# A change to a kernel

A Trainium2 kernel in raw Bass. Each change is traced through the code before it is run; then its result is given, and at the end why.

## The inputs

From the reference program:

~~~python
kernel_name = 'mk_recurrent_d1_jaxref_r2_96d178'
~~~

The reference program's inputs, by name, type and shape:

~~~text
L0_attn_x: float32 [8, 1024, 512]
L0_attn_local_qkv_w: float32 [512, 384]
L0_attn_sparse_qkv_w: float32 [512, 384]
L0_attn_memory_bank: float32 [64, 128]
L0_attn_memory_proj_w: float32 [512, 128]
L0_attn_mem_out_w: float32 [256, 128]
L0_attn_mem_out_b: float32 [128]
L0_attn_pred_in_w: float32 [512, 128]
L0_attn_pred_in_b: float32 [128]
L0_attn_pred1_w: float32 [128, 256]
L0_attn_pred1_b: float32 [256]
L0_attn_pred2_w: float32 [256, 128]
L0_attn_pred2_b: float32 [128]
L0_attn_warboss_w: float32 [512, 512]
L0_attn_warboss_b: float32 [512]
L0_ffn_w1: float32 [512, 2048]
L0_ffn_b1: float32 [2048]
L0_ffn_w2: float32 [2048, 512]
L0_ffn_b2: float32 [512]
~~~

## The kernel

This version passes the check below. Parts that the changes do not touch are left out, as marked.

~~~python
from contextlib import ExitStack
from dataclasses import dataclass
import concourse.bass as bass
from concourse import mybir
F32 = mybir.dt.float32
F32R = mybir.dt.float32r
I32 = mybir.dt.int32
ALU = mybir.AluOpType
ACT = mybir.ActivationFunctionType
AX_X = mybir.AxisListType.X
P = 128
B, S, D = 8, 1024, 512
HD, MEM = 128, 64
WIDTH = 2048
KT = D // P
HALF = 512
TILES = S // P
HTILES = HALF // P
CH = WIDTH // P
TOPK = max(1, int(S * 0.1))
ROUNDS = (TOPK + 7) // 8
ROUNDS_S = (TOPK // 2 + 7) // 8
STEPS = 2 + (2 * ROUNDS - 1) + (2 * ROUNDS_S - 1) + 2
SCALE = HD ** -0.5
EPS = 1e-5
LOWEST, HIGHEST = -3.0e38, 3.0e38
RSQRT_SEED = float(0x5F3759DF)
NEWTON = 3
WARM = 60
MP, PI, QL, QS, KL, KS, VL, VS = range(8)
JOBS = ["mp", "pi", "ql", "ms", "p1a", "p1b", "qs", "kl", "wt", "ks", "p2",
        "tr0", "tr1", "tr2", "tr3", "mo", "v01", "v23"]
FIRST_JOBS = ["mp", "pi", "ql", "ms", "p1a", "p1b", "qs", "kl", "ks", "v01", "wt", "tr0", "p2", "tr1", "mo", "tr2",
              "tr3", "v23"]
BANKS = 6
HALVES = 2 * B
LAST = HALVES - 1
U_KS, U_KL, U_VL, U_VS = 0, 2, 4, 6
T_QL, T_QS, T_MEM, T_PRED = range(4)
def jobs(n):
    return FIRST_JOBS if n == 0 else JOBS
ORDER = [(n, name) for n in range(HALVES) for name in jobs(n) if n < LAST or name[:2] != "tr"]
PLACE = {job: KT + i for i, job in enumerate(ORDER)}
OF_PLACE = {p: job for job, p in PLACE.items()}
def product(nc, out, w_hi, w_lo, x_hi, x_lo, first, last):
    nc.tensor.matmul(out, w_hi, x_hi, start=first, stop=False)
    nc.tensor.matmul(out, w_hi, x_lo, start=False, stop=False)
    return nc.tensor.matmul(out, w_lo, x_hi, start=False, stop=last)
def build(nc, x, w, out):
    xnT_d = nc.dram_tensor("xnT_scratch", [2 * B, P, KT, 2, HALF], F32)
    kv_d = nc.dram_tensor("kv_scratch", [B, P, 8, 2, HALF], F32)
    tile_d = nc.dram_tensor("tile_scratch", [B * TILES, P, 2, 4, P], F32)
    ffn_d = nc.dram_tensor("ffn_scratch", [CH, P, 2, 2, D], F32)
    with ExitStack() as outer:
        def sb(name, shape, dt):
            return outer.enter_context(nc.sbuf_tensor(name, shape, dt))
        def sem(name):
            return outer.enter_context(nc.semaphore(name))
        ident = sb("ident", [P, P], F32)
        ww_hi = sb("ww_hi", [P, KT, D], F32R)
        with nc.sbuf_tensor("ww_raw", [P, KT, D], F32) as ww_raw:
# ... lines 62 to 68 left out
        with nc.sbuf_tensor("ffn", [P, 2, 2, D], F32R) as ffn:
            pass
        shared = Shared(
# ... lines 72 to 74 left out
            scores=outer.enter_context(nc.psum_tensor("scores", [P, S], F32)),
# ... lines 76 to 81 left out
        first = stage1(nc, outer, x, w, xnT_d, kv_d, tile_d, ffn_d, shared)
# ... lines 83 to 85 left out
            def _(sp):
                first.sync(sp)
                second.sync(sp)
            @block.gpsimd
            def _(pool):
                first.gpsimd(pool)
                second.gpsimd(pool)
            @block.scalar
            def _(act):
                first.scalar(act)
                second.scalar(act)
            @block.vector
            def _(dve):
                first.vector(dve)
                second.vector(dve)
            @block.tensor
            def _(pe):
                first.tensor(pe)
                second.tensor(pe)
# ... lines 105 to 112 left out
class Shared:
# ... lines 114 to 134 left out
    kv_st: object
    tiles_st: object
    ks_first: object
    kl_first: object
# ... lines 139 to 156 left out
    def sc(self):
        return self.early[:, 0, :]
    def larger(self):
        return self.early[:, 1, 0:S // 2]
    def smaller(self):
        return self.early[:, 1, S // 2:S]
    def prob(self, i):
        return self.early[:, 2 + i, :]
    def top_l(self):
        return self.ranks[:, 0:8 * ROUNDS]
    def top_s(self):
        return self.ranks[:, 104:105 + 8 * ROUNDS_S]
    def ranked(self):
        return self.ranks[:, 168:169 + 8 * ROUNDS_S]
    def scalars(self):
        kth, nms, mxl, nml = (self.ranks[:, 232:233], self.ranks[:, 234:236], self.ranks[:, 236:237],
                              self.ranks[:, 238:239])
        return kth, nms, mxl, nml, self.ranks[:, 240:242], self.ranks[:, 242:244]
HI, LOW = 0, 1
W1, W2 = 0, 1
def stage1(nc, outer, x, w, xnT_d, kv_d, tile_d, ffn_d, shared):
# ... lines 178 to 180 left out
    scores = shared.scores
    kv_st, tiles_st = shared.kv_st, shared.tiles_st
    XP, PIN, WT = range(3)
    LO = ["xp", "pin", "gelu", "wt"]
    LOW_OF = {"mp": "xp", "pi": "pin", "wt": "wt"}
    KV_SLOT = {"ks": 0, "kl": 1}
    SM_LOADS, BIAS_LOADS = 4, 5
    MIXING_AT, MIXING_BEHIND = (2, 3, 4, 5), "v23"
    FFN_AT = {True: "ks", False: "qs"}
    CONSTS = 3
    with ExitStack() as ctx:
        def sb(name, shape, dt):
            return ctx.enter_context(nc.sbuf_tensor(name, shape, dt))
        def sem(name):
            return outer.enter_context(nc.semaphore(name))
        kv_out = sb("kv_out", [P, 4, 2, HALF], F32R)
        tiles_out = sb("tiles_out", [P, HTILES, 2, 4, P], F32R)
        wp_hi = sb("wp_hi", [P, KT, 8 * P], F32R)
        wp_lo = sb("wp_lo", [P, KT, 8 * P], F32R)
# ... lines 200 to 215 left out
        we = sb("we", [P, HTILES, 2, MEM], F32)
        wp = tiles_out[:, :, :, :, :].rearrange("p t i s n -> p t (i s n)").bitcast(F32)
        ffn = shared.ffn
        small = shared.small
# ... lines 220 to 226 left out
        ps = ctx.enter_context(nc.psum_tensor("ps1", [P, BANKS, 512], F32))
        mp_in = sem("mp_in")
        w_in = [sem(f"w_in{k}") for k in range(KT)]
        ww_in = sem("ww_in")
        sm_in = sem("sm_in")
        bias_in = sem("bias_in")
        rows_in = sem("rows_in")
        ffn_in = sem("ffn_in")
        ffn_h = sem("ffn_h")
        ffn_l = sem("ffn_l")
        ffn_st = sem("ffn_st")
        kv_l = sem("kv1_l")
        tiles_l = sem("tiles_l")
        consts = sem("consts")
        w_h = sem("w_h")
        w_split = sem("w_split")
        sm_split = sem("sm_split")
        bkT_ps = sem("bkT_ps")
        bkT_out = sem("bkT_out")
        bkT_split = sem("bkT_split")
        bm_ps = sem("bm_ps")
        bm_out = sem("bm_out")
        bm_split = sem("bm_split")
        x_in = sem("x_in")
        x0_in = [sem(f"x0_in{t}") for t in range(HTILES)]
# ... lines 252 to 267 left out
        def done(n, name):
            return PLACE[n, name] + 1
        def bank(n, name):
            return PLACE[n, name] % BANKS
        def bank_free(n, name):
            p = PLACE[n, name]
            return p - BANKS + 1 if p >= BANKS else None
        def lo(n, name):
            return n * len(LO) + LO.index(name) + 1
        def first(n):
            return n == 0
        def sync(sp):
# ... lines 280 to 290 left out
            def column(name):
                return w[name].rearrange("(p a) -> p a", a=1)
# ... lines 293 to 305 left out
            sp.dma_start(half_bias[:, :], w["warboss_b"].partition_broadcast(P)).then_inc(rows_in, 16)
            sp.dma_start(shared.ww_raw[:, :, :], w["warboss_w"].rearrange("(k p) n -> p k n", p=P)).then_inc(ww_in, 16)
            def load_ffn(chunk):
                raw = ffn[:, :, LOW, :].bitcast(F32)
                sp.dma_start(raw[:, W1, :].rearrange("p (k n) -> p k n", n=P),
                             w["w1"].rearrange("(k p) n -> p k n", p=P)[:, :, bass.ds(chunk * P, P)])\
                    .then_inc(ffn_in, 16)
                sp.dma_start(raw[:, W2, :], w["w2"].rearrange("(c p) n -> p c n", p=P)
                             [:, bass.ds(chunk, 1), :].rearrange("p c n -> p (c n)")).then_inc(ffn_in, 16)
            load_ffn(0)
            def first_tile():
                sp.wait_ge(kv_st, 32 * (LAST - 2))
                sp.wait_ge(tiles_st, 16 * (LAST - 2))
                sp.dma_start(shared.tl0[:, :, :, :].bitcast(F32).rearrange("p i s n -> p (i s n)"),
                             tile_d[0, :, :, :, :].rearrange("p i s n -> p (i s n)")).then_inc(shared.tl0_first, 16)
                sp.dma_start(shared.ks[:, :, :, :].bitcast(F32).rearrange("p u s n -> p (u s n)"),
                             kv_d[0, :, U_KS:U_KS + 2, :, :].rearrange("p u s n -> p (u s n)"))\
                    .then_inc(shared.ks_first, 16)
            def first_local():
                sp.dma_start(shared.kl[:, :, :, :].bitcast(F32).rearrange("p u s n -> p (u s n)"),
                             kv_d[0, :, U_KL:U_KL + 2, :, :].rearrange("p u s n -> p (u s n)"))\
                    .then_inc(shared.kl_first, 16)
            def first_slot():
                sp.wait_ge(job_done, done(LAST - 1, "v23"))
                sp.wait_ge(xnT_st, 16 * LAST)
                sp.dma_start(xnT[:, 0, :, :, :].bitcast(F32).rearrange("p k s n -> p (k s n)"),
                             xnT_d[0, :, :, :, :].rearrange("p k s n -> p (k s n)")).then_inc(shared.xnT_first, 16)
                sp.dma_start(shared.tl1[:, :, :, :].bitcast(F32).rearrange("p i s n -> p (i s n)"),
                             tile_d[1, :, :, :, :].rearrange("p i s n -> p (i s n)")).then_inc(shared.tl1_first, 16)
                sp.dma_start(shared.w10[:, :, :].bitcast(F32).rearrange("p s n -> p (s n)"),
                             ffn_d[0, :, W1, :, :].rearrange("p s n -> p (s n)")).then_inc(shared.w10_first, 16)
                sp.dma_start(shared.w12[:, :, :].bitcast(F32).rearrange("p s n -> p (s n)"),
                             ffn_d[2, :, W1, :, :].rearrange("p s n -> p (s n)")).then_inc(shared.w12_first, 16)
            def first_ffn():
                for to, of, ready in ((shared.w11[:, :, :], ffn_d[1, :, W1, :, :], shared.w11_first),
                                      (shared.w20[:, :, :], ffn_d[0, :, W2, :, :], shared.w20_first)):
                    sp.dma_start(to.bitcast(F32).rearrange("p s n -> p (s n)"),
                                 of.rearrange("p s n -> p (s n)")).then_inc(ready, 16)
            def steps(b):
                for hh in range(2):
                    n = 2 * b + hh
                    def load_half():
                        sp.wait_ge(xn_ready, n + 2)
                        sp.dma_start(xin[:, :, :],
                                     x[bass.ds(b + 1, 1), hh * HALF:(hh + 1) * HALF, :]
                                     .rearrange("a (t p) d -> p (a t) d", p=P)).then_inc(x_in, 16)
                    if n < LAST - 1:
                        load_half()
                    if n == LAST:
                        first_slot()
                    sp.wait_ge(xlo_ready, KT * (n + 1))
                    sp.dma_start(xnT_d[bass.ds(n, 1), :, :, :, :].rearrange("a p k s n -> p (a k s) n"),
                                 xnT[:, hh, :, :, :].bitcast(F32).rearrange("p k s n -> p (k s) n")).then_inc(xnT_st, 16)
                    def store_kv(first_slot):
                        own = slice(first_slot, first_slot + 2)
                        sp.dma_start(kv_d[bass.ds(b, 1), :, :, :, :]
                                     .rearrange("a p (u h) s n -> p (a u) h (s n)", h=2)[:, own, hh, :],
                                     kv_out[:, own, :, :].bitcast(F32).rearrange("p u s n -> p u (s n)")).then_inc(kv_st, 16)
                    if n == LAST - 2:
                        first_tile()
                    if n == LAST - 1:
                        first_local()
                    def store_ffn():
                        sp.wait_ge(ffn_l, n + 1)
                        sp.dma_start(ffn_d[bass.ds(n, 1), :, :, :, :].rearrange("a p i s n -> p (a i s n)"),
                                     ffn[:, :, :, :].bitcast(F32).rearrange("p i s n -> p (i s n)")).then_inc(ffn_st, 16)
                    if not first(n):
                        store_ffn()
                    sp.wait_ge(kv_l, 4 * n + 2)
                    store_kv(0)
                    def store_tiles():
                        sp.wait_ge(tiles_l, 4 * n + 4)
                        sp.dma_start(tile_d[bass.ds(n * HTILES, HTILES), :, :, :, :]
                                     .rearrange("t p i s n -> p t (i s n)"),
                                     tiles_out[:, :, :, :, :].bitcast(F32).rearrange("p t i s n -> p t (i s n)"))\
                            .then_inc(tiles_st, 16)
                    if first(n):
                        store_ffn()
                        store_tiles()
                    sp.wait_ge(ffn_st, 16 * n + 16)
                    if n < LAST:
                        load_ffn(n + 1)
                    else:
                        first_ffn()
                    if not first(n):
                        store_tiles()
                    sp.wait_ge(kv_l, 4 * n + 4)
                    store_kv(2)
            for b in range(B):
                steps(b)
            sp.wait_ge(xnT_st, 16 * 2 * B)
        def gpsimd(pool):
            pool.memset(sm[MEM:P, 6, :], 0.0).then_inc(consts, 1)
            pool.wait_ge(consts, 1)
            pool.memset(ident[:, :], 0.0).then_inc(consts, 1)
            pool.wait_ge(consts, 2)
            pool.affine_select(out=ident[:, :], in_=ident[:, :], compare_op=ALU.not_equal, fill=1.0,
                               base=0, pattern=[[-1, P]], channel_multiplier=1).then_inc(consts, 1)
            def left(value, hi, ready):
                pool.tensor_tensor(value, value.bitcast(F32), hi.bitcast(F32), ALU.subtract).then_inc(ready, 1)
            def steps(b):
                for hh in range(2):
                    n = 2 * b + hh
                    slots = {"ql": T_QL, "qs": T_QS, "kl": "kl", "ks": "ks", "p2": T_PRED, "mo": T_MEM,
                             "v01": 0, "v23": 1}
                    for name in (name for name in jobs(n) if name in slots):
                        slot = slots[name]
                        pool.wait_ge(bank_read, done(n, name))
                        if name in ("kl", "ks"):
                            left(kv_out[:, KV_SLOT[name], LOW, :], kv_out[:, KV_SLOT[name], HI, :], kv_l)
                        elif name in ("v01", "v23"):
                            c = slice(2 * P * slot, 2 * P * (slot + 1))
                            left(kv_out[:, 2:4, LOW, c], kv_out[:, 2:4, HI, c], kv_l)
                        else:
                            left(tiles_out[:, :, LOW, slot, :], tiles_out[:, :, HI, slot, :], tiles_l)
                        if name == FFN_AT[first(n)]:
                            pool.wait_ge(ffn_h, n + 1)
                            left(ffn[:, :, LOW, :], ffn[:, :, HI, :], ffn_l)
            for b in range(B):
                steps(b)
        def scalar(act):
            def weights(k):
                act.wait_ge(w_in[k], 32)
                nc.scalar.activation(wp_hi[:, k, 2 * P:8 * P], wp[:, k, 2 * P:8 * P], ACT.Copy).then_inc(w_h, 1)
            def tokens(k):
                act.wait_ge(job_done, k + 1)
                nc.scalar.activation(xnT[:, 0, k, HI, :], ps[:, k, :], ACT.Copy).then_inc(bank_read, 1)
            for t in (1, 3):
                act.dma_start(xin[:, t, :], x[0, t * P:(t + 1) * P, :]).then_inc(x0_in[t], 16)
# ... lines 435 to 443 left out
            def steps(b):
                for hh in range(2):
                    n = 2 * b + hh
                    for name in jobs(n):
# ... lines 448 to 459 left out
                            for t in range(HTILES):
                                last = nc.scalar.activation(we[:, t, 0, :], mscore[:, t, :], ACT.Exp,
                                                            bias=nmx[:, t:t + 1], accum_out=esum[:, t:t + 1])
                        elif name in ("p1a", "p1b"):
                            c = int(name == "p1b")
                            last = nc.scalar.activation(gelu[:, c, :], src, ACT.Gelu, bias=b_p1[:, c:c + 1])
                        elif name in ("ql", "qs", "p2", "mo"):
                            if name == "ql":
                                if first(n):
                                    act.wait_ge(w_first, 1)
                                    act.wait_ge(w_split, 5)
                                else:
                                    act.wait_ge(tiles_st, 16 * n)
                            slot = {"ql": T_QL, "qs": T_QS, "p2": T_PRED, "mo": T_MEM}[name]
                            value = tiles_out[:, :, LOW, slot, :].bitcast(F32)
                            high = tiles_out[:, :, HI, slot, :]
                            src = src.rearrange("p (t n) -> p t n", n=P)
                            if name in ("p2", "mo"):
                                bias = b_p2 if name == "p2" else b_mo
                                nc.scalar.activation(value, src, ACT.Identity, bias=bias[:, :])
                                last = nc.scalar.activation(high, src, ACT.Identity, bias=bias[:, :])
                            else:
                                nc.scalar.activation(value, src, ACT.Copy)
                                last = nc.scalar.activation(high, src, ACT.Copy)
                        elif name in ("kl", "ks"):
                            if name == "kl":
                                if not first(n):
                                    act.wait_ge(kv_st, 32 * n)
                            nc.scalar.activation(kv_out[:, KV_SLOT[name], LOW, :].bitcast(F32), src, ACT.Copy)
                            last = nc.scalar.activation(kv_out[:, KV_SLOT[name], HI, :], src, ACT.Copy)
                        elif name in ("v01", "v23"):
                            c = slice(2 * P * int(name == "v23"), 2 * P * int(name == "v23") + 2 * P)
                            src = src.rearrange("p (t h n) -> p t h n", t=2, h=2)
                            nc.scalar.activation(kv_out[:, 2:4, LOW, c].bitcast(F32)
                                                 .rearrange("p h (t n) -> p t h n", n=P), src, ACT.Copy)
                            last = nc.scalar.activation(kv_out[:, 2:4, HI, c]
                                                        .rearrange("p h (t n) -> p t h n", n=P), src, ACT.Copy)
                        else:
                            k = int(name[2])
                            if k == 0:
                                act.wait_ge(xlo_ready, KT * (n + 1))
                                if not first(n):
                                    act.wait_ge(xnT_st, 16 * n)
                            last = nc.scalar.activation(xnT[:, 1 - hh, k, HI, :], src, ACT.Copy)
                        last.then_inc(bank_read, 1)
                        if (n, name) == (0, "mp"):
# ... lines 506 to 514 left out
                        if name == MIXING_BEHIND and n in MIXING_AT:
                            k = MIXING_AT.index(n)
                            act.wait_ge(ww_in, 16)
                            nc.scalar.activation(ww_hi[:, k, :], shared.ww_raw[:, k, :], ACT.Copy).then_inc(ww_h, 1)
                        if (n, name) == (LAST - 1, "qs"):
                            act.wait_ge(shared.ss_done, 1)
                            nc.scalar.activation(shared.sc(), scores[:, :], ACT.Copy, scale=SCALE)\
                                .then_inc(shared.sc_ready, 1)
                        if (n, name) == (LAST, "pi"):
                            act.wait_ge(shared.nml_ready, 1)
                            nc.scalar.activation(shared.prob(0), scores[:, :], ACT.Exp, bias=nml[:, :], scale=SCALE,
                                                 accum_out=sums[:, 0:1]).then_inc(shared.el_ready, 1)
                            act.wait_ge(shared.nms_ready, 1)
                            nc.scalar.activation(shared.prob(1), shared.sc(), ACT.Exp, bias=nms[:, 0:1])\
                                .then_inc(shared.es_ready, 1)
                        if (n, name) == (LAST, "mo"):
                            act.wait_ge(shared.invl_ready, 1)
                            nc.scalar.activation(shared.prob(0), shared.prob(0), ACT.Copy, scale=inv[:, 0:1])\
                                .then_inc(shared.pl_ready, 1)
                        if name == FFN_AT[first(n)]:
                            act.wait_ge(ffn_in, 32 * n + 32)
                            nc.scalar.activation(ffn[:, :, HI, :], ffn[:, :, LOW, :].bitcast(F32), ACT.Copy)\
                                .then_inc(ffn_h, 1)
            for b in range(B):
                steps(b)
        def vector(dve):
            def subtract(out, value, hi):
                return nc.vector.tensor_tensor(out, value, hi.bitcast(F32), ALU.subtract)
            def layer_norm_parts(n):
                if not first(n):
                    nc.vector.sem_clear(ln_step)
                if not first(n):
                    dve.wait_ge(x_in, 16 * n)
                step = [0]
                def link(ins):
                    ins.then_inc(ln_step, 1)
                    step[0] = step[0] + 1
                    dve.wait_ge(ln_step, step[0])
# ... lines 553 to 577 left out
            def layer_norm(n):
                for _ in layer_norm_parts(n):
                    pass
# ... lines 581 to 586 left out
            for k in range(KT):
                dve.wait_ge(bank_read, k + 1)
                subtract(xnT[:, 0, k, LOW, :], ps[:, k, :], xnT[:, 0, k, HI, :])\
                    .then_inc(xlo_ready, 1)
            def low_weights(m, size):
                c = slice(m * P, (m + size) * P)
                subtract(wp_lo[:, :, c], wp[:, :, c], wp_hi[:, :, c]).then_inc(w_split, 1)
            dve.wait_ge(w_h, 1 + KT)
            low_weights(QL, 1)
            low_weights(QS, 1)
            def small_weights():
                dve.wait_ge(sm_in, 16 * SM_LOADS)
                dve.wait_ge(consts, CONSTS)
                nc.vector.tensor_copy(sm_hi[:, :, :], sm[:, 0:6, :]).then_inc(sm_split, 1)
                dve.wait_ge(sm_split, 1)
                subtract(sm_lo[:, :, :], sm[:, 0:6, :], sm_hi[:, :, :]).then_inc(sm_split, 1)
            top_l, top_s, ranked = shared.top_l(), shared.top_s(), shared.ranked()
            larger, smaller, step = shared.larger(), shared.smaller(), shared.step
            def first_search():
                done = [1]
                def count(ins):
                    ins.then_inc(step, 1)
                    done[0] += 1
                    return done[0]
# ... lines 611 to 616 left out
                for r in range(ROUNDS):
                    own = slice(8 * r, 8 * r + 8)
                    dve.wait_ge(step, l_step)
                    l_step = count(nc.vector.max(top_l[:, own], larger[:, :]))
                    if r < ROUNDS_S:
                        own_s = slice(1 + 8 * r, 9 + 8 * r)
                        dve.wait_ge(step, s_step)
                        s_step = count(nc.vector.max(top_s[:, own_s], smaller[:, :]))
                    if r < ROUNDS - 1:
                        dve.wait_ge(step, l_step)
                        l_step = count(nc.vector.match_replace(larger[:, :], top_l[:, own], larger[:, :], LOWEST))
                    if r < ROUNDS_S - 1:
                        dve.wait_ge(step, s_step)
# ... lines 630 to 643 left out
            def steps(b):
                for hh in range(2):
# ... lines 646 to 660 left out
                    if n in parts:
                        next(parts[n])
                    if n == LAST:
                        dve.wait_ge(shared.sl_done, 1)
                        nc.vector.tensor_reduce(mxl[:, :], scores[:, :], AX_X, ALU.max).then_inc(shared.nml_step, 1)
# ... lines 666 to 669 left out
                    part = ps[:, bank(n, "ms"), :].rearrange("p (t i m) -> p t i m", i=2, m=MEM)
                    nc.vector.tensor_copy(mscore[:, :, :], part[:, :, 1, :]).then_inc(ms_step, 1)
                    dve.wait_ge(ms_step, 2 * n + 1)
                    nc.vector.tensor_tensor(mscore[:, :, :], mscore[:, :, :], part[:, :, 0, :], ALU.add)\
# ... lines 674 to 712 left out
                    for k in range(KT):
                        dve.wait_ge(bank_read, done(n, f"tr{k}"))
                        subtract(xnT[:, 1 - hh, k, LOW, :], ps[:, bank(n, f"tr{k}"), :],
                                 xnT[:, 1 - hh, k, HI, :]).then_inc(xlo_ready, 1)
                    if first(n):
                        dve.wait_ge(rows_in, 16 * 2)
# ... lines 719 to 730 left out
        def tensor(pe):
            def transposes(k, bk):
                for t in range(HTILES):
                    last = nc.tensor.transpose(ps[:, bk, t * P:(t + 1) * P], xn[:, t, k * P:(k + 1) * P],
                                               ident[:, :])
                return last
# ... lines 737 to 739 left out
            def first_transposes(t, k):
                return nc.tensor.transpose(ps[:, k, t * P:(t + 1) * P], xn[:, t, k * P:(k + 1) * P], ident[:, :])
# ... lines 742 to 769 left out
            def bank_projection():
                pe.wait_ge(bkT_split, 1)
                pe.wait_ge(sm_split, 2)
                product(nc, scores[:, 0:P], bkT_s[:, 0, :, :], bkT_s[:, 1, :, :], sm_hi[:, 1, :],
                        sm_lo[:, 1, :], True, True).then_inc(bm_ps, 1)
            def first_scores(slot, keys, ready):
                tl0 = shared.tl0
                for j in range(2):
                    last = product(nc, scores[:, j * 512:(j + 1) * 512], tl0[:, HI, slot, :], tl0[:, LOW, slot, :],
                                   keys[:, j, HI, :], keys[:, j, LOW, :], True, True)
                last.then_inc(ready, 1)
# ... lines 781 to 871 left out
def stage2(nc, outer, x, xnT_d, kv_d, tile_d, ffn_d, shared, out):
# ... lines 873 to 875 left out
    HC = CH // HTILES
    BC = 2 * CH
    W1_RING, W2_RING, TL_RING = 2, 4, 4
    kv_st, tiles_st = shared.kv_st, shared.tiles_st
    SLOTS = B * TILES
    CHUNKS = HALVES * CH
    with ExitStack() as ctx:
        def sb(name, shape, dt):
            return ctx.enter_context(nc.sbuf_tensor(name, shape, dt))
        def sem(name):
            return outer.enter_context(nc.semaphore(name))
# ... lines 887 to 908 left out
        hid = ctx.enter_context(nc.psum_tensor("hid", [P, HALF], F32))
        o = ctx.enter_context(nc.psum_tensor("o", [P, D], F32))
        acc = ctx.enter_context(nc.psum_tensor("acc", [P, HTILES, D], F32))
# ... lines 912 to 942 left out
        R_SUMS, R_GATE = 1, 4
        R_MAX, R_INVERSE = (5, 2, 5, 3), (6, 3, 6, 4)
        R_MIX_EVEN, R_MIX_ODD = 1, (None, 5, None, 7)
        def known_first(v, least):
            return v < least
        def mixed_of(m):
            return pT[:, 0, :] if m == SLOTS - 1 else mixed[:, m % 3, :]
        def h_of(C, c):
            if C >= CHUNKS - 2:
                return xnT[:, 0, c % 2, HI, :], xnT[:, 0, c % 2, LOW, :]
            return h_hi[:, c % 2, :], h_lo[:, c % 2, :]
        def head_raw():
            return pT[:, 0, :]
        def last_tanh(t):
            return sc[t // 2][:, (t % 2) * D:(t % 2 + 1) * D]
        def residual_of(m):
            return {SLOTS - 2: larger, SLOTS - 1: smaller}[m] if m >= SLOTS - 2 else xin[:, m % 2, :]
        def sync(sp):
            def load_w1(C, c):
                if C >= CHUNKS:
                    return
                sp.wait_ge(f1_done, C - W1_RING + 1)
                sp.dma_start(w1[c % W1_RING].bitcast(F32).rearrange("p s n -> p (s n)"),
                             ffn_d[c % CH, :, W1, :, :].rearrange("p s n -> p (s n)"))\
                    .then_inc(w1_in[c % W1_RING], 16)
            def load_w2(C, c):
                if C >= CHUNKS:
                    return
                if not known_first(C, W2_RING):
                    sp.wait_ge(f2_done, C - W2_RING + 1)
                sp.dma_start(w2[c % W2_RING].bitcast(F32).rearrange("p s n -> p (s n)"),
                             ffn_d[c % CH, :, W2, :, :].rearrange("p s n -> p (s n)"))\
                    .then_inc(w2_in[c % W2_RING], 16)
            def load_kv(unit, src):
                sp.dma_start(units[unit][:, :, :, :].bitcast(F32).rearrange("p u s n -> p (u s n)"),
                             kv_d[bass.ds(src, 1), :, unit:unit + 2, :, :]
                             .rearrange("a p u s n -> p (a u s n)")).then_inc(kv_in[unit], 16)
            def load_xn(h, parity, src):
                if not known_first(h, 2):
                    sp.wait_ge(f1_done, CH * (h - 1))
                for k in range(KT):
                    sp.dma_start(xnT[:, parity, k, :, :].bitcast(F32).rearrange("p s n -> p (s n)"),
                                 xnT_d[bass.ds(src, 1), :, k, :, :].rearrange("a p s n -> p (a s n)"))\
                        .then_inc(xnT_in[parity][k], 16)
            def load_tl(m, T, src):
                if not known_first(m, TL_RING):
                    sp.wait_ge(mix_done, m - TL_RING + 1)
                sp.dma_start(tl[T % TL_RING][:, :, :, :].bitcast(F32).rearrange("p i s n -> p (i s n)"),
                             tile_d[bass.ds(src, 1), :, :, :, :].rearrange("a p i s n -> p (a i s n)"))\
                    .then_inc(tl_in[T % TL_RING], 16)
            def load_x(m):
                b, T = m // TILES, m % TILES
                if m >= SLOTS - 2:
                    sp.wait_ge(masked, SLOTS)
                elif not known_first(m, 2):
                    sp.wait_ge(fin_ready, m - 1)
                ready = xr_last[T % 2] if m >= SLOTS - 2 else xr_in[T % 2]
                sp.dma_start(residual_of(m), x[b, T * P:(T + 1) * P, :]).then_inc(ready, 16)
            def store(m):
                b, T = m // TILES, m % TILES
                if m < SLOTS - HTILES:
                    sp.wait_ge(fin_ready, m + 1)
                else:
                    sp.wait_ge(fin_last, m + 1 + HTILES - SLOTS)
                sp.dma_start(out[b, T * P:(T + 1) * P, :], gate[:, T % HTILES, :]).then_inc(out_st[T % HTILES], 16)
            def slot(m):
                b, T, F = m // TILES, m % TILES, m - 1
                C = c = HC * F
                nb = b + 1
                def finished():
                    if not known_first(m, 5):
                        store(m - 5)
                    if not known_first(m, 3):
                        load_x(m - 3)
                    if m + 2 < SLOTS:
                        load_tl(m + 2, T + 2, m + 2)
# ... lines 1019 to 1021 left out
                if T == 0 and b < B:
                    sp.wait_ge(pv_done, m - 1)
                    load_kv(U_VL, b)
                if m > 1:
                    load_w1(C + 2, c + 2)
                    load_w2(C + 3, c + 3)
                if F % TILES == 1:
                    load_xn(2 * (F // TILES) + 1, 1, 2 * (F // TILES) + 1)
                if F % TILES == HTILES + 1 and F // TILES < B - 1:
                    load_xn(2 * (F // TILES) + 2, 0, 2 * (F // TILES) + 2)
                load_w1(C + 3, c + 3)
                if m == 1:
                    sp.wait_ge(tiles_st, 16 * HALVES)
                    load_w2(1, 1)
                    sp.wait_ge(kv_st, 32 * HALVES)
                    load_kv(U_VL, 0)
                    load_tl(2, 2, 2)
                    load_w2(2, 2)
                    load_w2(3, 3)
                if T == TILES - 1 and nb < B:
                    sp.wait_ge(sl_done, m + 1)
                    load_kv(U_KL, nb)
                load_w2(C + 4, c + 4)
                if T % 2 == 1:
                    finished()
# ... lines 1047 to 1057 left out
            for m in range(1, SLOTS + 1):
                slot(m)
            for m in (SLOTS - 2, SLOTS - 1):
                load_x(m)
# ... lines 1062 to 1065 left out
        def scalar(act):
            def sparse_scores(m, parity):
                act.wait_ge(ss_done, m + 1)
                if not known_first(m, 2):
                    act.wait_ge(masked, m - 1)
                nc.scalar.activation(sc[parity], scores[:, :], ACT.Copy, scale=SCALE).then_inc(sc_ready, 1)
            def chunk(C, c):
                act.wait_ge(f1_done, C + 1)
                if not known_first(C, 2):
                    act.wait_ge(h_l, C - 1)
                    if C < CHUNKS - 2:
                        act.wait_ge(f2_done, C - 1)
                bias = b1[:, c % CH:c % CH + 1]
                src = o if C == 1 else hid
                nc.scalar.activation(h32[:, c % 2, :], src[:, :], ACT.Relu, bias=bias)
                nc.scalar.activation(h_of(C, c)[0], src[:, :], ACT.Relu, bias=bias).then_inc(h_h, 1)
            def transposed(g, t):
# ... lines 1083 to 1086 left out
                for j in range(2):
                    if not known_first(i, 1):
                        act.wait_ge(pT_l, 2 * i - 1 + j)
                    c = slice(j * 512, (j + 1) * 512)
                    nc.scalar.activation(pT[:, j, :], scores[:, c], ACT.Copy)
                    nc.scalar.activation(pT_s[:, j * HTILES:(j + 1) * HTILES, HI, t, :],
                                         scores[:, c].rearrange("p (t n) -> p t n", n=P), ACT.Copy)\
                        .then_inc(pT_h, 1)
            def head_out(g, head):
                act.wait_ge(pv_done, g + 1)
                act.wait_ge(pT_l, 4 * g + 4)
                nc.scalar.activation(head_raw(), o[:, :], ACT.Copy).then_inc(at_h, 1)
            def gates(m, t):
                act.wait_ge(sum_ready, m + 1)
                if not known_first(m, 1):
                    act.wait_ge(gate_ready, m)
                nc.scalar.activation(th[:, :], gate[:, t, :], ACT.Tanh,
                                     scale=0.5).then_inc(tanh_ready, 1)
            def sparse_probabilities(m, own):
                act.wait_ge(invs_ready, m + 1)
                nc.scalar.activation(prob[own], prob[own], ACT.Copy, scale=inv[:, 1:2]).then_inc(ps_ready, 1)
            def sparse_exponents(m, T):
                act.wait_ge(nms_ready, m + 1)
                nc.scalar.activation(prob[1 + T % 2], sc[T % 2], ACT.Exp,
                                     bias=nms[:, T % 2:T % 2 + 1]).then_inc(es_ready, 1)
            def local_exponents(m):
                act.wait_ge(nml_ready, m + 1)
                nc.scalar.activation(prob[0], scores[:, :], ACT.Exp, bias=nml[:, :], scale=SCALE,
                                     accum_out=sums[:, 0:1]).then_inc(el_ready, 1)
            def local_probabilities(m):
                act.wait_ge(invl_ready, m + 1)
                nc.scalar.activation(prob[0], prob[0], ACT.Copy, scale=inv[:, 0:1])\
                    .then_inc(pl_ready, 1)
            def slot(m):
                T, F = m % TILES, m - 1
                C = c = HC * F
# ... lines 1123 to 1150 left out
            for m in range(1, SLOTS):
                slot(m)
            last = SLOTS - 1
            C = c = HC * last
# ... lines 1155 to 1168 left out
        def gpsimd(pool):
            def lo(out_, value, hi_, ready):
                return nc.gpsimd.tensor_tensor(out_, value, hi_.bitcast(F32), ALU.subtract).then_inc(ready, 1)
            def chunk(C, c):
                pool.wait_ge(h_h, C + 1)
                high, low = h_of(C, c)
                lo(low, h32[:, c % 2, :], high, h_l)
            def transposed(g, t):
                i = 2 * g + t
                for j in range(2):
                    pool.wait_ge(pT_h, 2 * i + j + 1)
                    half = slice(j * HTILES, (j + 1) * HTILES)
                    lo(pT_s[:, half, LOW, t, :], pT[:, j, :].rearrange("p (t n) -> p t n", n=P),
                       pT_s[:, half, HI, t, :], pT_l)
            def head_out(g, head):
                pool.wait_ge(at_h, g + 1)
                at, second = head_raw()[:, 0:2 * P], head_raw()[:, 2 * P:4 * P]
                nc.gpsimd.tensor_tensor(at, at, second, ALU.add).then_inc(at_step, 1)
                pool.wait_ge(at_step, 2 * g + 1)
                nc.gpsimd.tensor_copy(at_hi[:, head, :], at).then_inc(at_step, 1)
                pool.wait_ge(at_step, 2 * g + 2)
                lo(at_lo[:, head, :], at, at_hi[:, head, :], at_l)
            def residual(m):
                t = m % HTILES
                pool.wait_ge(gate_ready, m + 1)
                pool.wait_ge(mix_ready, m + 1)
                nc.gpsimd.tensor_tensor(gate[:, t, :], gate[:, t, :], mixed_of(m), ALU.mult)\
                    .then_inc(prod_ready, 1)
                pool.wait_ge(prod_ready, m + 1)
                pool.wait_ge(xr_in[m % 2], 8 * (m - m % 2) + 16)
                nc.gpsimd.tensor_tensor(gate[:, t, :], gate[:, t, :], residual_of(m), ALU.add)\
                    .then_inc(fin_ready, 1)
            def slot(m):
                C = c = HC * (m - 1)
# ... lines 1203 to 1221 left out
        def vector(dve):
            def apply_threshold(m, T):
                dve.wait_ge(step, 1 + STEPS * (T + 1))
                dve.wait_ge(es_ready, m + 1)
                nc.vector.scalar_tensor_tensor(out=prob[1 + T % 2], in0=sc[T % 2], scalar=kth[:, :],
                                               in1=prob[1 + T % 2], op0=ALU.is_ge, op1=ALU.mult,
                                               accum_out=sums[:, 1:2]).then_inc(masked, 1)
                dve.wait_ge(masked, m + 1)
                nc.vector.reciprocal(inv[:, 1:2], sums[:, 1:2]).then_inc(invs_ready, 1)
            def sums_of_half(h, tiles=range(HTILES)):
                for t in tiles:
                    if t < HTILES - 1:
                        dve.wait_ge(ffn_done, (HTILES - 1) * h + t + 1)
                    else:
                        dve.wait_ge(f2_done, CH * (h + 1))
                    if not known_first(h, 1):
                        dve.wait_ge(out_st[t], 16 * h)
                    nc.vector.tensor_tensor(gate[:, t, :], acc[:, t, :], b2[:, :], ALU.add).then_inc(sum_ready, 1)
            def gates(m, t):
                dve.wait_ge(tanh_ready, m + 1)
                nc.vector.scalar_tensor_tensor(out=gate[:, t, :], in0=th[:, :], scalar=1.0, in1=gate[:, t, :],
                                               op0=ALU.add, op1=ALU.mult).then_inc(gate_ready, 1)
            def mix(m):
                dve.wait_ge(mix_done, m + 1)
                if not known_first(m, 3) and m < SLOTS - 1:
                    dve.wait_ge(prod_ready, m - 2)
                nc.vector.scalar_tensor_tensor(out=mixed_of(m), in0=o[:, :], scalar=0.5, in1=half_bias[:, :],
                                               op0=ALU.mult, op1=ALU.add).then_inc(mix_ready, 1)
            def full_max(m):
                dve.wait_ge(sl_done, m + 1)
                nc.vector.tensor_reduce(mxl[:, :], scores[:, :], AX_X, ALU.max).then_inc(nml_step, 1)
                dve.wait_ge(nml_step, m + 1)
                nc.vector.tensor_scalar(nml[:, :], mxl[:, :], -SCALE, None, ALU.mult).then_inc(nml_ready, 1)
            def full_inverse(m):
                dve.wait_ge(el_ready, m + 1)
                nc.vector.reciprocal(inv[:, 0:1], sums[:, 0:1]).then_inc(invl_ready, 1)
# ... lines 1258 to 1260 left out
                def count(ins):
                    ins.then_inc(step, 1)
                    done[0] += 1
                    return done[0]
# ... lines 1265 to 1306 left out
            def slot(m):
                T = m % TILES
                apply_threshold(m - 1, (T - 1) % TILES)
                if T == 0:
                    nc.vector.sem_clear(step)
                    nc.vector.memset(top_s[:, 0:1], HIGHEST).then_inc(step, 1)
                    dve.wait_ge(step, 1)
                search(m, T)
# ... lines 1315 to 1339 left out
        def tensor(pe):
            def f1(C, c, h):
                r, parity = c % W1_RING, (c // CH) % 2
                if C == 0:
                    pe.wait_ge(shared.bank_read, PLACE[LAST, "wt"] + 1)
                    pe.wait_ge(shared.w10_first, 16)
                    pe.wait_ge(shared.xnT_first, 16)
                elif C == 1:
                    pe.wait_ge(shared.bank_read, PLACE[LAST, "ks"] + 1)
                    pe.wait_ge(shared.w11_first, 16)
                elif C == 2:
# ... lines 1351 to 1364 left out
            def f2(C, c, h, tiles=range(HTILES)):
# ... lines 1366 to 1372 left out
                for t in tiles:
# ... lines 1374 to 1380 left out
                    elif c % CH == CH - 1:
                        last.then_inc(ffn_done, 1)
            def head_scores(r, slot, unit, done):
                for j in range(2):
                    last = product(nc, scores[:, j * 512:(j + 1) * 512], tl[r][:, HI, slot, :],
                                   tl[r][:, LOW, slot, :], units[unit][:, j, HI, :], units[unit][:, j, LOW, :],
                                   True, True)
                last.then_inc(done, 1)
            def transposes(own):
                for j in range(TILES):
                    last = nc.tensor.transpose(scores[:, j * P:(j + 1) * P], prob[own][:, j * P:(j + 1) * P],
                                               ident[:, :])
                last.then_inc(tr_done, 1)
# ... lines 1394 to 1407 left out
            def mix(m, r):
                n = slice((r % 2) * P, (r % 2 + 1) * P)
                for j in range(2):
                    product(nc, o[:, :], at_hi[:, j, n], at_lo[:, j, n], ww_hi[:, j, :], ww_lo[:, j, :],
                            j == 0, False)
                for j in (T_MEM, T_PRED):
                    last = product(nc, o[:, :], tl[r][:, HI, j, :], tl[r][:, LOW, j, :], ww_hi[:, j, :],
                                   ww_lo[:, j, :], False, j == T_PRED)
                last.then_inc(mix_done, 1)
            def sparse_scores(m, T, b):
                r = T % TL_RING
                if m == 1:
                    pe.wait_ge(shared.tl1_first, 16)
                else:
                    pe.wait_ge(tl_in[r], 16 * (m // TL_RING) + (16 if r > 1 else 0))
                if T == 0:
                    pe.wait_ge(kv_in[U_KS], 16 * b)
                head_scores(r, T_QS, U_KS, ss_done)
            def slot(m):
                b, T, F = m // TILES, m % TILES, m - 1
                C, c = HC * F, HC * (F % TILES)
# ... lines 1429 to 1514 left out
def program(nc, ins, out):
    names = {n.removeprefix("L0_attn_").removeprefix("L0_ffn_"): a for n, a in ins.items()}
    build(nc, names["x"], names, out)
_OUT = ((B, S, D), "float32")
_ORDER = ["L0_attn_x", "L0_attn_local_qkv_w", "L0_attn_sparse_qkv_w", "L0_attn_memory_bank",
# ... lines 1520 to 1522 left out
def kernel(**inputs):
# ... lines 1524 to 1529 left out
    for name in _ORDER:
        a = _np.ascontiguousarray(inputs[name])
        arrays[f"in_{name}"] = a
        args[name] = nc.dram_tensor(f"in_{name}", a.shape, _mybir.dt.from_np(a.dtype), kind="ExternalInput").ap()
    shape, dtype = _OUT
    out = nc.dram_tensor("out_0", shape, _mybir.dt.from_np(_np.dtype(dtype)), kind="ExternalOutput").ap()
# ... lines 1536 to 1539 left out
~~~

## The check

Each version is built for the chip and then run in the instruction-level simulator with its race detector on. The run must end, and the outputs must be finite and agree with the reference within bounds. A version can fail by a data race, a semaphore race, a deadlock, NaN or inf, wrong values, a read of memory that it has not written, or a refusal by the build. The simulator fills memory that was never written with NaN and refuses most reads of bytes that still belong to an earlier tile.

## Change 1, to the kernel above

~~~diff
--- before.py
+++ after.py
@@ -315,7 +315,7 @@
             load_ffn(0)
             def first_tile():
                 sp.wait_ge(kv_st, 32 * (LAST - 2))
-                sp.wait_ge(tiles_st, 16 * (LAST - 2))
+                sp.wait_ge(tiles_st, 16 * (LAST - 2) + 48)
                 sp.dma_start(shared.tl0[:, :, :, :].bitcast(F32).rearrange("p i s n -> p (i s n)"),
                              tile_d[0, :, :, :, :].rearrange("p i s n -> p (i s n)")).then_inc(shared.tl0_first, 16)
                 sp.dma_start(shared.ks[:, :, :, :].bitcast(F32).rearrange("p u s n -> p (u s n)"),
@@ -369,26 +369,35 @@
                         sp.wait_ge(ffn_l, n + 1)
                         sp.dma_start(ffn_d[bass.ds(n, 1), :, :, :, :].rearrange("a p i s n -> p (a i s n)"),
                                      ffn[:, :, :, :].bitcast(F32).rearrange("p i s n -> p (i s n)")).then_inc(ffn_st, 16)
-                    if not first(n):
+                    def store_first_tiles(slot):
+                        own = slice(slot, slot + 2)
+                        for part in (HI, LOW):
+                            sp.dma_start(tile_d[bass.ds(n * HTILES, HTILES), :, part, own, :]
+                                         .rearrange("t p i n -> p t (i n)"),
+                                         tiles_out[:, :, part, own, :].bitcast(F32).rearrange("p t i n -> p t (i n)"))\
+                                .then_inc(tiles_st, 16)
+                    if first(n):
+                        sp.wait_ge(tiles_l, 2)
+                        store_first_tiles(0)
+                    else:
                         store_ffn()
                     sp.wait_ge(kv_l, 4 * n + 2)
                     store_kv(0)
-                    def store_tiles():
-                        sp.wait_ge(tiles_l, 4 * n + 4)
-                        sp.dma_start(tile_d[bass.ds(n * HTILES, HTILES), :, :, :, :]
-                                     .rearrange("t p i s n -> p t (i s n)"),
-                                     tiles_out[:, :, :, :, :].bitcast(F32).rearrange("p t i s n -> p t (i s n)"))\
-                            .then_inc(tiles_st, 16)
                     if first(n):
                         store_ffn()
-                        store_tiles()
+                        sp.wait_ge(tiles_l, 4)
+                        store_first_tiles(2)
                     sp.wait_ge(ffn_st, 16 * n + 16)
                     if n < LAST:
                         load_ffn(n + 1)
                     else:
                         first_ffn()
                     if not first(n):
-                        store_tiles()
+                        sp.wait_ge(tiles_l, 4 * n + 4)
+                        sp.dma_start(tile_d[bass.ds(n * HTILES, HTILES), :, :, :, :]
+                                     .rearrange("t p i s n -> p t (i s n)"),
+                                     tiles_out[:, :, :, :, :].bitcast(F32).rearrange("p t i s n -> p t (i s n)"))\
+                            .then_inc(tiles_st, 16)
                     sp.wait_ge(kv_l, 4 * n + 4)
                     store_kv(2)
             for b in range(B):
@@ -418,7 +427,7 @@
                             left(kv_out[:, 2:4, LOW, c], kv_out[:, 2:4, HI, c], kv_l)
                         else:
                             left(tiles_out[:, :, LOW, slot, :], tiles_out[:, :, HI, slot, :], tiles_l)
-                        if name == FFN_AT[first(n)]:
+                        if name == FFN_AT[n < 2]:
                             pool.wait_ge(ffn_h, n + 1)
                             left(ffn[:, :, LOW, :], ffn[:, :, HI, :], ffn_l)
             for b in range(B):
@@ -469,8 +478,10 @@
                                     act.wait_ge(w_first, 1)
                                     act.wait_ge(w_split, 5)
                                 else:
-                                    act.wait_ge(tiles_st, 16 * n)
+                                    act.wait_ge(tiles_st, 16 * n + (48 if n > 1 else 16))
                             slot = {"ql": T_QL, "qs": T_QS, "p2": T_PRED, "mo": T_MEM}[name]
+                            if (n, name) == (1, "p2"):
+                                act.wait_ge(tiles_st, 64)
                             value = tiles_out[:, :, LOW, slot, :].bitcast(F32)
                             high = tiles_out[:, :, HI, slot, :]
                             src = src.rearrange("p (t n) -> p t n", n=P)
@@ -531,7 +542,7 @@
                             act.wait_ge(shared.invl_ready, 1)
                             nc.scalar.activation(shared.prob(0), shared.prob(0), ACT.Copy, scale=inv[:, 0:1])\
                                 .then_inc(shared.pl_ready, 1)
-                        if name == FFN_AT[first(n)]:
+                        if name == FFN_AT[n < 2]:
                             act.wait_ge(ffn_in, 32 * n + 32)
                             nc.scalar.activation(ffn[:, :, HI, :], ffn[:, :, LOW, :].bitcast(F32), ACT.Copy)\
                                 .then_inc(ffn_h, 1)
@@ -1031,7 +1042,7 @@
                     load_xn(2 * (F // TILES) + 2, 0, 2 * (F // TILES) + 2)
                 load_w1(C + 3, c + 3)
                 if m == 1:
-                    sp.wait_ge(tiles_st, 16 * HALVES)
+                    sp.wait_ge(tiles_st, 16 * HALVES + 48)
                     load_w2(1, 1)
                     sp.wait_ge(kv_st, 32 * HALVES)
                     load_kv(U_VL, 0)
~~~

### Trace

1. Hunks in order.
- `first_tile` waits `tiles_st` for 16·13+48.
- The sync body gains `store_first_tiles(slot)`. At n = 0 four DMAs on `tiles_st` replace one: slots 0:2 HI and LOW, then slots 2:4 HI and LOW. For n > 0 the single store stays.
- gpsimd and scalar use `FFN_AT[n < 2]`, which moves half 1's ffn split from behind "qs" to behind "ks".
- Scalar "ql" waits 16n+48 for n > 1 and 32 for n = 1. At (1, "p2") it adds a wait for 64.
- Stage 2 at m = 1 waits 16·16+48.

2. Do the totals agree? Half 0 adds 4·16 = 64 and each later half adds 16, so after n halves the total is 64+16(n−1) = 16n+48.
- n = 2: "ql" waits 80 = 64+16.
- n = 13: `first_tile` waits 256 = 64+12·16. SP issues it before half 13's store, so this is every increment issued so far.
- n = 15: "ql" waits 288 = 64+14·16.
- Stage 2: 304 = 64+15·16.
Each of these values is a full count. Other waits on `tiles_st` in omitted lines cannot be judged.

3. Are the slices legal and complete? `tile_d` is [64, P, 2, 4, P]. `tile_d[ds(0,4), :, part, own, :]` leaves t=4, p=128, i=2, n=128, rearranged to p, t, 256. `tiles_out[:, :, part, own, :]` leaves p=128, t=4, i=2, n=128 and gives the same shape. The partition stays in dim 0 and the inner run is 256·4 = 1024 bytes. HI and LOW times slots {0,1} and {2,3} cover all eight parts of each tile, so nothing is left unwritten.

4. Are the bytes ready at half 0? FIRST_JOBS gives the pool order ql, qs, kl, ks, v01, p2, mo, v23. `left(..., tiles_l)` therefore counts 1 for ql, 2 for qs, 3 for p2 and 4 for mo. Each is preceded by `pool.wait_ge(bank_read, done(n, name))`, which covers ACT's HI write. `tiles_l` ≥ 2 covers slots T_QL = 0 and T_QS = 1. `tiles_l` ≥ 4 covers T_MEM = 2 and T_PRED = 3. ACT's half-0 writes of slots 3 and 2 are disjoint from the bytes the first two DMAs read. The alias `wp` over `tiles_out` is guarded before ql by `act.wait_ge(w_split, 5)`, as before.

5. Can the earlier wait on SP, or the moved ffn split, form a cycle? At n = 0 SP waits `tiles_l` 2, then `kv_l` 2, then `ffn_l` 1, then `tiles_l` 4. Pool produces them in the order ql, qs, kl, ks, ffn, p2, mo, and none of these needs a store to finish. SP then waits `ffn_st` 16, issues `load_ffn(1)`, waits `kv_l` 4 and stores.
At n = 1 SP waits `ffn_l` 2. Pool gives it behind ks, which needs ACT's kl and ks. ACT's kl waits `kv_st` 32, whose two stores SP issued in half 0. ACT's `ffn_in` ≥ 64 is met by `load_ffn(1)`, issued before. ACT's "ql" and "p2" at n = 1 need only half-0 stores. No cycle arises.

6. Is the ffn buffer still safe at n = 1? ACT converts after `ffn_in` 64, Pool subtracts after `ffn_h` 2, SP stores after `ffn_l` 2, and the next load waits `ffn_st` 32. Both engines moved to the same name, so the counts still match. At n = 2 `FFN_AT[False]` is "qs" in both places. This chain is intact.

7. Which stores does ACT's new `wait_ge(tiles_st, 32)` at (1, "ql") stand for? ACT then overwrites slot 0, and at qs slot 1, HI and LOW. It needs both DMAs of `store_first_tiles(0)`, call them A and B, 16 each. C and D of `store_first_tiles(2)` increment the same semaphore. Can C be issued before A and B have finished?
Between B and C the SP waits are `kv_l` 2, `ffn_l` 1 and `tiles_l` 4. All three come from Pool's arithmetic and none from a DMA completion. `store_kv(0)` and `store_ffn()` are only issued there. `sp.wait_ge(ffn_st, 16 * n + 16)` comes after D. So A, B, C and D may all be in flight.

8. Does ACT reach that wait only once A and B are complete by another route? ACT at n = 0 goes on through mo, tr2, tr3, v23 and then mp and pi of half 1. C and D become issuable once Pool finishes mo, so they can be out before or while ACT waits. The printed ACT lines there wait on job and buffer semaphores and `xlo_ready`. At n = 0 neither "ql" nor "tr0" waits on a store, and ACT's first `kv_st` wait (kl, n = 1) is later. ACT lines between are partly left out, and nothing printed orders A and B before C.

9. Does SP queue order rescue it? All four have 128 partitions outermost, so each runs on 16 engines. By the Trainium skill's DMA page, each engine posts its own +1, strongly ordered only behind that engine's earlier writes. The same page warns that two DMAs in flight sharing one semaphore can satisfy an intermediate count with the later one's early increments. Example: engines 0–7 have posted for A, B, C and D, giving 8·4 = 32, while engines 8–15 have posted nothing. The wait passes while A and B still read `tiles_out` slots 0 and 1 for half of their data. The threshold 32 is therefore met by different increments.

10. Does an older line show the same pattern to be accepted? ACT's `xnT_st` 16n at tr0 has two stores outstanding at most. Between the half-0 and half-1 xnT stores, however, SP passes `wait_ge(ffn_st, 16)` for a DMA issued later, on all 16 engines. Its strongly ordered increments follow the earlier write on each engine, which is a separation A/B and C/D lack. `kv_st` is always awaited at the full sum, and `w_in[k]` and `xnT_in[parity][k]` get one semaphore each. The old code awaited `tiles_st` only at full sums.

11. Is the second new wait, 64 at (1, "p2"), sound? Half 1's own store needs `tiles_l` 8, hence p2 and mo of half 1, which follow this wait on ACT. Only A–D can supply the 64, so it is a full sum. It comes after ql and qs have already written, so it does not protect those slots.

12. Weighing. Totals, slices, readiness and the ffn move all close. The open fault is `tiles_st` ≥ 32 at (1, "ql"), an intermediate threshold over four unordered DMAs. The semaphore ambiguity precedes the possible overwrite of slots 0 and 1, so a semaphore race is the expected first report. The remaining doubt is whether the race detector treats DMAs of one queue as completing in order, which would let the version pass.

Verdict before the run: it fails with a semaphore race (chance of passing: 36 in 100).

### Result

The version failed with a semaphore race.

~~~text
SemaphoreRace: Activation (I-4014) waits for semaphore $102 tiles_st >= 32, which can be met by SP (I-85) (incremented it to 16), SP (I-86) (incremented it to 32) and also by SP (I-92) (incremented it to 48), SP (I-93) (incremented it to 64): on hardware the wait may pass after either.
~~~

## Trying a fix

Steps 7 and 9 found it: I-85 and I-86 are `store_first_tiles(0)`, I-92 and I-93 are `store_first_tiles(2)`, and I-4014 is "ql"'s new 32 wait at n = 1. The later pair can be made to follow the first pair's completion; an SP wait supplies that without another semaphore.

~~~diff
--- before.py
+++ after.py
@@ -387,4 +387,5 @@
                         store_ffn()
                         sp.wait_ge(tiles_l, 4)
+                        sp.wait_ge(tiles_st, 32)
                         store_first_tiles(2)
                     sp.wait_ge(ffn_st, 16 * n + 16)
~~~

When SP waits for 32, only the first two stores have been issued, so 32 is their full sum. The later two increments are then ordered after those that "ql" counts. No total changes, and the awaited DMAs need nothing further from an engine, so no cycle arises. The wait for 64 and the later full sums still hold. The remaining risk is a left-out wait on `tiles_st` or a fault that this report hid. Chance of passing: 88 in 100.

The patched version passed the check.

The run confirms the forecast: the patch cures the fault, since the second pair's increments now follow the first pair's on every engine. It was not run on a chip. All four half-0 tile stores and the moved ffn split stay; what it gives up is the overlap of the second pair with an unfinished first pair. The forecast's risk from a left-out wait or a hidden fault did not show.

## Why change 1 failed

The Trainium skill's DMA page gives the rule: a DMA's 16 engines post separately, so an intermediate count does not say which DMA has landed. For DMA increments like these, one that a wait does not count is safe only when it is ordered after the wait or after the increments that the wait counted.

The starting kernel used one half-0 store and awaited 16n, the full sum issued by then.

A chip is exposed too (not run): ACT can overwrite slots 0 and 1 of `tiles_out` while the first pair still reads them, which would put wrong queries into `tile_d`.

The trace in hindsight. The verdict before the run was right. Steps 7 to 9 decided it. The example 8·4 = 32 recounts correctly. The totals 80, 256, 288 and 304 also agree with the code, as does the full sum of 64 in step 11, and the patched version keeps them all.

Step 8 misplaces ACT's waits: no printed ACT line from half 0's "mo" to half 1's "pi" waits, and half 0's wait for `xlo_ready` is at "tr0", which runs before "mo". So step 8 rested partly on left-out ACT lines. The result settles that doubt, since the checker found nothing ordering the first pair before the second. It also settles step 12's doubt: DMAs from one queue are not taken to complete in order. The trace named no second fault, and the patched version's pass showed none.

To carry over. When several DMAs share a semaphore, as after one store is split, compare each wait with every increment that can be outstanding at that point. A threshold meant for the first pieces is unsound if a later piece's increment is ordered neither after the wait nor after the increments that the wait counts.
